# First full version of a macaron block (MoE FFN, rotary attention, MoE FFN) as a hand-synchronised five-engine kernel with per-engine loops

A Trainium2 kernel in raw Bass, reviewed for correctness before it was run.

## The reference

~~~python
import numpy as np
import jax
import jax.numpy as jnp
def _softmax(x, axis=-1):
    return jax.nn.softmax(x, axis=axis)
def _gelu(x):
    return jax.nn.gelu(x, approximate=True)
def _silu(x):
    return jax.nn.silu(x)
def _sigmoid(x):
    return jax.nn.sigmoid(x)
def _layernorm(x, axis=-1, eps=1e-05):
    m = jnp.mean(x, axis=axis, keepdims=True)
    v = jnp.var(x, axis=axis, keepdims=True)
    return (x - m) / jnp.sqrt(v + eps)
def _scatter_add(tgt, idx, src, axis=0):
    return tgt.at[idx].add(src)
def _segment_sum(src, seg, n):
    return jax.ops.segment_sum(src, seg, n)
kernel_name = 'mk_macaron_d1_jaxref_r8_658e68'
def setup_inputs(seed: int=0):
    np.random.seed(seed)
    _w = jnp.asarray
    def _L0_attn_setup():
        import jax, jax.numpy as jnp
        import numpy as np
        D_MODEL = 128
        N_HEADS = 16
        HEAD_DIM = D_MODEL // N_HEADS
        SCALE = HEAD_DIM ** (-0.5)
        def apply_rotary(x):
            seq_len = x.shape[-2]
            freqs = 10000.0 ** (jnp.arange(0, HEAD_DIM, 2.0, dtype=jnp.float32) / HEAD_DIM)
            t = jnp.arange(seq_len, dtype=jnp.float32)
            angles = t[:, None] * freqs[None, :]
            sin = jnp.sin(angles)[None, None]
            cos = jnp.cos(angles)[None, None]
            x1, x2 = (x[..., ::2], x[..., 1::2])
            return jnp.concatenate([x1 * cos - x2 * sin, x2 * cos + x1 * sin], axis=-1)
        key = jax.random.key(seed)
        ks = jax.random.split(key, 5)
        B, T = (2, 256)
        std = D_MODEL ** (-0.5)
        return {'x': jax.random.normal(ks[0], (B, T, D_MODEL), dtype=jnp.float32), 'qkv_w': jax.random.normal(ks[1], (D_MODEL, 3 * D_MODEL), dtype=jnp.float32) * std, 'qkv_b': jnp.zeros((3 * D_MODEL,), dtype=jnp.float32), 'out_w': jax.random.normal(ks[2], (D_MODEL, D_MODEL), dtype=jnp.float32) * std, 'out_b': jnp.zeros((D_MODEL,), dtype=jnp.float32)}
    _L0_attn_in = _L0_attn_setup()
    def _L0_ffn_setup():
        import jax, jax.numpy as jnp
        import numpy as np
        B, T, C = (4, 256, 128)
        E, F, K = (8, 256, 2)
        key = jax.random.key(seed)
        k0, k1, k2, k3 = jax.random.split(key, 4)
        s = lambda d: 1.0 / np.sqrt(d)
        x = jax.random.normal(k0, (B, T, C), dtype=jnp.float32)
        Wr = jax.random.normal(k1, (E, C), dtype=jnp.float32) * s(C)
        W1 = jax.random.normal(k2, (E, 2 * F, C), dtype=jnp.float32) * s(C)
        W2 = jax.random.normal(k3, (E, C, F), dtype=jnp.float32) * s(F)
        return {'x': x, 'Wr': Wr, 'W1': W1, 'W2': W2}
    _L0_ffn_in = _L0_ffn_setup()
    _d = {'L0_attn_x': _L0_attn_in['x'], 'L0_attn_qkv_w': _L0_attn_in['qkv_w'], 'L0_attn_qkv_b': _L0_attn_in['qkv_b'], 'L0_attn_out_w': _L0_attn_in['out_w'], 'L0_attn_out_b': _L0_attn_in['out_b'], 'L0_ffn_Wr': _L0_ffn_in['Wr'], 'L0_ffn_W1': _L0_ffn_in['W1'], 'L0_ffn_W2': _L0_ffn_in['W2']}
    _x0 = _d['L0_attn_x']
    _d['L0_attn_x'] = jax.random.normal(jax.random.fold_in(jax.random.key(seed), 1), (4, 1024, 128), dtype=_x0.dtype)
    del _x0
    return _d
def reference(L0_attn_x, L0_attn_qkv_w, L0_attn_qkv_b, L0_attn_out_w, L0_attn_out_b, L0_ffn_Wr, L0_ffn_W1, L0_ffn_W2):
    def _L0_attn_ref(x, qkv_w, qkv_b, out_w, out_b):
        import jax, jax.numpy as jnp
        import numpy as np
        D_MODEL = 128
        N_HEADS = 16
        HEAD_DIM = D_MODEL // N_HEADS
        SCALE = HEAD_DIM ** (-0.5)
        def apply_rotary(x):
            seq_len = x.shape[-2]
            freqs = 10000.0 ** (jnp.arange(0, HEAD_DIM, 2.0, dtype=jnp.float32) / HEAD_DIM)
            t = jnp.arange(seq_len, dtype=jnp.float32)
            angles = t[:, None] * freqs[None, :]
            sin = jnp.sin(angles)[None, None]
            cos = jnp.cos(angles)[None, None]
            x1, x2 = (x[..., ::2], x[..., 1::2])
            return jnp.concatenate([x1 * cos - x2 * sin, x2 * cos + x1 * sin], axis=-1)
        B, T, D = x.shape
        qkv = x @ qkv_w + qkv_b
        q, k, v = jnp.split(qkv, 3, axis=-1)
        def to_heads(a):
            return a.reshape(B, T, N_HEADS, HEAD_DIM).transpose(0, 2, 1, 3)
        q, k, v = (to_heads(q), to_heads(k), to_heads(v))
        q = apply_rotary(q)
        k = apply_rotary(k)
        scores = jnp.einsum('bhqd,bhkd->bhqk', q, k) * SCALE
        weights = jax.nn.softmax(scores, axis=-1)
        attn = jnp.einsum('bhqk,bhkd->bhqd', weights, v)
        attn = attn.transpose(0, 2, 1, 3).reshape(B, T, D)
        return attn @ out_w + out_b
    def _L0_ffn_ref(x, Wr, W1, W2):
        import jax, jax.numpy as jnp
        import numpy as np
        B, T, C = (4, 256, 128)
        E, F, K = (8, 256, 2)
        Bb, Tt, Cc = x.shape
        flat = x.reshape(-1, Cc)
        N = flat.shape[0]
        logits = flat @ Wr.T
        weights, ids = jax.lax.top_k(logits, K)
        weights = jax.nn.softmax(weights, axis=-1)
        rows = jnp.arange(N)[:, None]
        router_weights = jnp.zeros((N, E), dtype=flat.dtype).at[rows, ids].add(weights)
        h = jnp.einsum('nc,efc->nef', flat, W1)
        val, gate = (h[..., :F], h[..., F:])
        act = val * jax.nn.silu(gate)
        expert_outputs = jnp.einsum('nef,ecf->nec', act, W2)
        out = jnp.einsum('nec,ne->nc', expert_outputs, router_weights)
        return out.reshape(Bb, Tt, Cc)
    x = L0_attn_x
    x = x + 0.5 * _L0_ffn_ref(_layernorm(x, axis=-1), L0_ffn_Wr, L0_ffn_W1, L0_ffn_W2)
    x = x + _L0_attn_ref(_layernorm(x, axis=-1), L0_attn_qkv_w, L0_attn_qkv_b, L0_attn_out_w, L0_attn_out_b)
    x = x + 0.5 * _L0_ffn_ref(_layernorm(x, axis=-1), L0_ffn_Wr, L0_ffn_W1, L0_ffn_W2)
    return x
_drawn_inputs = setup_inputs
def setup_inputs(seed=0):
    import zlib
    import numpy as np
    out = dict(_drawn_inputs(seed))
    spreads = {'L0_attn_qkv_b': (0.0, 0.1), 'L0_attn_out_b': (0.0, 0.1)}
    factors = {}
    for name, (base, spread) in spreads.items():
        noise = np.random.default_rng([zlib.crc32(name.encode()), seed]).standard_normal(out[name].shape)
        drawn = base * np.exp(spread * noise) if base else spread * noise
        out[name] = jnp.asarray(drawn.astype(out[name].dtype))
    for name, factor in factors.items():
        out[name] = (out[name] * factor).astype(out[name].dtype)
    return out
~~~

## The kernel

A first version; none has passed the check yet.

The kernel keeps all 4096 tokens resident in `X` and runs half-weighted MoE, 16-head attention and half-weighted MoE in place, with every engine running its own loop and ordered by counting semaphores. Rotated q and k are split into three bf16 parts stacked on 72 rows, so bf16 matmuls give fp32-grade scores. The negated row maximum enters as three more rows against ones in `K`. Values are padded with ones so that one matmul yields numerator and denominator. Expert matmuls, SiLU, gating and accumulation are pipelined, and the next chunk's norm and routing are placed inside the current chunk.

~~~python
from contextlib import ExitStack
import numpy as np
import concourse.bass as bass
from concourse import mybir
F32 = mybir.dt.float32
BF16 = mybir.dt.bfloat16
U32 = mybir.dt.uint32
I32 = mybir.dt.int32
ALU = mybir.AluOpType
ACT = mybir.ActivationFunctionType
AX_X = mybir.AxisListType.X
P = 128
B, T, D = 4, 1024, 128
H, HD = 16, 8
E, F = 8, 256
N = B * T
EPS = 1e-5
SCALE = float(HD) ** -0.5
CH = 512
TPC = CH // P
NCH = N // CH
CPB = T // CH
NH = B * H
KB = T // P
PARTS = 3
STACK = PARTS * PARTS * HD
ROWS = STACK + PARTS
QG = T // 4
VW = 32
QSLOTS = 4
PSLOTS = 4
NEWTON = 4
def at_least(eng, sem, count):
    if isinstance(count, int) and count <= 0:
        return
    eng.wait_ge(sem, count)
class Order:
    def __init__(self, eng, sem):
        self.eng, self.sem, self.base, self.k = eng, sem, 0, 0
    def start(self, base):
        self.base, self.k = base, 0
    def mark(self, ins):
        self.k += 1
        ins.then_inc(self.sem, 1)
    def wait(self):
        self.eng.wait_ge(self.sem, self.base + self.k)
    def then(self, ins):
        self.mark(ins)
        self.wait()
def steps(eng, count, per, body):
    rounds = count // per
    for u in range(per):
        body(0, u)
    with eng.Fori(1, rounds - 1) as r:
        for u in range(per):
            body(r, u)
    for u in range(per):
        body(rounds - 1, u)
def build(nc, x_in, qkv_w, qkv_b, v_b, out_w, out_b, wr_t, w1_t, w2_t, cos_t, sin_t, out):
    q_stack = nc.dram_tensor("q_stack", (NH, PARTS, HD, T), BF16).ap()
    k_stack = nc.dram_tensor("k_stack", (NH, PARTS, HD, T), BF16).ap()
    o_parts = nc.dram_tensor("o_parts", (NH, P, QG), F32).ap()
    with ExitStack() as ctx:
        def sb(name, shape, dt=F32):
            return ctx.enter_context(nc.sbuf_tensor(name, shape, dt))
        def sem(name):
            return ctx.enter_context(nc.semaphore(name))
        w1 = sb("w1", [P, E, 2 * F])
        w2 = sb("w2", [P, E, F // P, D])
        wr = sb("wr", [P, E])
        wqkv = sb("wqkv", [P, 5, D])
        bqk = sb("bqk", [P, 4])
        bv = sb("bv", [P, D])
        wo = sb("wo", [P, D])
        bo = sb("bo", [P, D])
        cos = sb("cos", [P, T])
        sin = sb("sin", [P, T])
        ident = sb("ident", [P, P])
        identb = sb("identb", [P, P], BF16)
        expert_id = sb("expert_id", [P, E])
        X = sb("X", [P, N // P, D])
        V = sb("V", [P, B, H, KB, HD])
        stats = sb("stats", [P, TPC, 6])
        mv = sb("mv", [P, TPC, 2])
        var = sb("var", [P, TPC])
        half_var = sb("half_var", [P, TPC])
        rstd = sb("rstd", [P, TPC])
        tmp = sb("tmp", [P, TPC])
        xn = sb("xn", [P, 2, TPC, D])
        xnT = sb("xnT", [P, 2, CH])
        logits = sb("logits", [P, TPC, E])
        top = sb("top", [P, TPC, 8])
        top_id = sb("top_id", [P, TPC, 8], U32)
        top_idf = sb("top_idf", [P, TPC, 2])
        gap = sb("gap", [P, TPC])
        tanh_gap = sb("tanh_gap", [P, TPC])
        wt = sb("wt", [P, 2, TPC])
        pick = sb("pick", [P, 2, TPC, E])
        rw = sb("rw", [P, 2, TPC, E])
        sg = sb("sg", [P, 2, CH])
        act = sb("act", [P, 2, 2, CH])
        rot = sb("rot", [P, 2, 2, CH])
        qf = sb("qf", [P, 2, CH])
        rest = sb("rest", [P, 2, CH])
        parts = sb("parts", [P, 2, PARTS, CH], BF16)
        Q = sb("Q", [P, QSLOTS, T], BF16)
        K = sb("K", [P, QSLOTS, T], BF16)
        probs = sb("probs", [P, PSLOTS, T])
        vh = sb("vh", [P, 2, KB, VW])
        mx = sb("mx", [P, 2, 2, KB])
        negm = sb("negm", [P, 2, KB])
        mparts = sb("mparts", [P, 2, PARTS, KB], BF16)
        mrow = sb("mrow", [PARTS * KB, 2, P], BF16)
        ot = sb("ot", [P, 2, QG])
        att = sb("att", [P, CH])
        den = sb("den", [P, CH])
        rden = sb("rden", [P, CH])
        attn = sb("attn", [P, CH])
        ps = ctx.enter_context(nc.psum_tensor("ps", [P, 8, 512], F32))
        hid = [ps[:, 0, :], ps[:, 1, :], ps[:, 2, :], ps[:, 3, :]]
        ypsum = [ps[:, 4 + s, :].rearrange("p (t c) -> p t c", t=TPC) for s in range(2)]
        tpsum = ps[:, 6, :]
        rpsum = ps[:, 7, 0:TPC * E].rearrange("p (t e) -> p t e", t=TPC)
        score = [ps[:, 2 * s:2 * s + 2, :] for s in range(2)]
        maxps = [ps[:, 4 + s, :] for s in range(2)]
        opsum = [ps[:, 6 + s, 0:QG] for s in range(2)]
        mpsum = [ps[0:PARTS * KB, 6 + s, 0:P // 2].bitcast(BF16) for s in range(2)]
        w_loaded = sem("w_loaded")
        x_loaded = sem("x_loaded")
        consts_ready = sem("consts_ready")
        pool_order = sem("pool_order")
        norm_order = sem("norm_order")
        route_order = sem("route_order")
        xn_ready = sem("xn_ready")
        xT_in_psum = sem("xT_in_psum")
        xnT_ready = sem("xnT_ready")
        xnT_used = sem("xnT_used")
        logits_in_psum = sem("logits_in_psum")
        gap_ready = sem("gap_ready")
        tanh_ready = sem("tanh_ready")
        route_ready = sem("route_ready")
        gate_in_psum = sem("gate_in_psum")
        value_in_psum = sem("value_in_psum")
        silu_done = sem("silu_done")
        act_ready = sem("act_ready")
        y_in_psum = sem("y_in_psum")
        acc_done = sem("acc_done")
        qkv_in_psum = sem("qkv_in_psum")
        qkv_read = sem("qkv_read")
        rot_ready = sem("rot_ready")
        rot_sum = sem("rot_sum")
        hi_ready = sem("hi_ready")
        rest_ready = sem("rest_ready")
        mid_ready = sem("mid_ready")
        lo_ready = sem("lo_ready")
        stored = [sem("q_stored"), sem("k_stored")]
        head_loaded = [sem(f"head_loaded{u}") for u in range(QSLOTS)]
        max_in_psum = sem("max_in_psum")
        max_read = sem("max_read")
        max_ready = sem("max_ready")
        mparts_ready = sem("mparts_ready")
        mT_in_psum = sem("mT_in_psum")
        mrow_ready = sem("mrow_ready")
        mrow_loaded = [sem(f"mrow_loaded{u}") for u in range(QSLOTS)]
        vh_ready = sem("vh_ready")
        scores_in_psum = sem("scores_in_psum")
        probs_ready = sem("probs_ready")
        probs_used = sem("probs_used")
        ot_ready = sem("ot_ready")
        ot_stored = [sem(f"ot_stored{s}") for s in range(2)]
        att_loaded = sem("att_loaded")
        attn_ready = sem("attn_ready")
        proj_in_psum = sem("proj_in_psum")
        waits_passed = sem("waits_passed")
        out_stored = sem("out_stored")
        add_order = sem("add_order")
        bias_added = sem("bias_added")
        def alone(eng):
            eng.sem_inc(waits_passed, 1)
        block = ctx.enter_context(nc.Block())
        @block.sync
        def _(sp):
            for c in range(NCH):
                sp.dma_start(X[:, TPC * c:TPC * (c + 1), :],
                             x_in[CH * c:CH * (c + 1), :].rearrange("(t p) d -> p t d", p=P)).then_inc(x_loaded, 16)
                if c == 0:
                    sp.dma_start(wr[:], wr_t).then_inc(w_loaded, 16)
                    sp.dma_start(w1[:], w1_t).then_inc(w_loaded, 16)
                    sp.dma_start(w2[:], w2_t).then_inc(w_loaded, 16)
            sp.dma_start(wqkv[:], qkv_w).then_inc(w_loaded, 16)
            sp.dma_start(bqk[:], qkv_b).then_inc(w_loaded, 16)
            sp.dma_start(bv[:], v_b.to_broadcast((P, D))).then_inc(w_loaded, 16)
            sp.dma_start(wo[:], out_w).then_inc(w_loaded, 16)
            sp.dma_start(bo[:], out_b.to_broadcast((P, D))).then_inc(w_loaded, 16)
            sp.dma_start(cos[:], cos_t).then_inc(w_loaded, 16)
            sp.dma_start(sin[:], sin_t).then_inc(w_loaded, 16)
            def store_parts(r, u):
                for w, stack in ((0, q_stack), (1, k_stack)):
                    sp.wait_ge(lo_ready, 4 * r + 2 * u + w + 1)
                    for i in range(PARTS):
                        dst = stack[bass.ds(r * H, H), i, :, u * CH:(u + 1) * CH]
                        sp.dma_start(dst, parts[:, w, i, :]).then_inc(stored[w], 16)
            steps(sp, NCH, CPB, store_parts)
            for w in range(2):
                sp.wait_ge(stored[w], 16 * PARTS * NCH)
            def load_head(r, u):
                n = QSLOTS * r + u
                at_least(sp, probs_used, KB * (n - QSLOTS + 1))
                for j in range(PARTS):
                    at = j * PARTS * HD
                    sp.dma_start(Q[at:at + PARTS * HD, u, :],
                                 q_stack[bass.ds(n, 1)].rearrange("n i d t -> (n i d) t")).then_inc(head_loaded[u], 16)
                    sp.dma_start(K[at:at + PARTS * HD, u, :],
                                 k_stack[bass.ds(n, 1), j, :, :].to_broadcast((PARTS, HD, T))).then_inc(head_loaded[u], 16)
            def load_mrow(r, u):
                n = QSLOTS * r + u
                sp.wait_ge(mrow_ready, n + 1)
                for i in range(PARTS):
                    sp.dma_start(Q[STACK + i:STACK + i + 1, u, :].rearrange("p (t c) -> p t c", t=KB),
                                 mrow[i * KB:(i + 1) * KB, u % 2, :]).then_inc(mrow_loaded[u], 16)
            def store_o(r, u):
                n = QSLOTS * r + u
                sp.wait_ge(ot_ready, n + 1)
                sp.dma_start(o_parts[bass.ds(n, 1)].rearrange("n p q -> (n p) q"), ot[:, u % 2, :]).then_inc(ot_stored[u % 2], 16)
            def later(r, u, by):
                return r + (u + by) // QSLOTS, (u + by) % QSLOTS
            sp.wait_ge(consts_ready, 3)
            load_head(0, 0)
            load_head(0, 1)
            load_head(0, 2)
            load_mrow(0, 0)
            def head(r, u, load=True, rows=True):
                if not (isinstance(r, int) and r == 0 and u == 0):
                    store_o(*later(r, u, -1))
                if rows:
                    load_mrow(*later(r, u, 1))
                if load:
                    load_head(*later(r, u, 3))
            for u in range(QSLOTS):
                head(0, u)
            with sp.Fori(1, NH // QSLOTS - 1) as r:
                for u in range(QSLOTS):
                    head(r, u)
            last = NH // QSLOTS - 1
            for u in range(QSLOTS):
                head(last, u, load=u < 1, rows=u < 3)
            store_o(last, QSLOTS - 1)
            for s in range(2):
                sp.wait_ge(ot_stored[s], 16 * NH // 2)
            def load_att(r, u):
                c = CPB * r + u
                at_least(sp, proj_in_psum, c)
                for g in range(2):
                    src = o_parts[bass.ds(r * H, H)]
                    at = 32 * (2 * u + g)
                    sp.dma_start(att[:, g * QG:(g + 1) * QG], src[:, at:at + HD, :]).then_inc(att_loaded, 16)
                    sp.dma_start(den[:, g * QG:(g + 1) * QG], src[:, at + HD:at + 2 * HD, :]).then_inc(att_loaded, 16)
            def store_out(c):
                sp.wait_ge(acc_done, E * (NCH + c + 1))
                row = c * CH
                sp.dma_start(out[bass.ds(row, CH), :].rearrange("(t p) d -> p t d", p=P),
                             X[:, bass.ds(c * TPC, TPC), :]).then_inc(out_stored, 16)
            load_att(0, 0)
            load_att(0, 1)
            def tail(r, u):
                load_att(*((r + 1, u)))
                store_out(CPB * r + u)
            with sp.Fori(0, NCH // CPB - 1) as r:
                for u in range(CPB):
                    tail(r, u)
            for u in range(CPB):
                store_out(NCH - CPB + u)
            sp.wait_ge(out_stored, 16 * NCH)
        @block.gpsimd
        def _(pool):
            seq = Order(pool, pool_order)
            seq.then(nc.gpsimd.memset(ident[:], 0.0))
            seq.then(nc.gpsimd.affine_select(out=ident[:], in_=ident[:], compare_op=ALU.not_equal, fill=1.0,
                                             base=0, pattern=[[-1, P]], channel_multiplier=1))
            nc.gpsimd.tensor_copy(identb[:], ident[:]).then_inc(consts_ready, 1)
            for e in range(E):
                seq.mark(nc.gpsimd.memset(expert_id[:, e:e + 1], float(e)))
            seq.then(nc.gpsimd.memset(vh[:], 1.0))
            seq.then(nc.gpsimd.memset(Q[64:96, :, :], 0.0))
            nc.gpsimd.memset(K[64:96, :, :], 1.0).then_inc(consts_ready, 2)
            def split(r, u):
                for w in range(2):
                    z = 4 * r + 2 * u + w
                    pool.wait_ge(rot_ready, z + 1)
                    at_least(pool, mid_ready, z - 1)
                    nc.gpsimd.tensor_tensor(qf[:, w, :], rot[:, w, 0, :], rot[:, w, 1, :], ALU.add).then_inc(rot_sum, 1)
                    pool.wait_ge(rot_sum, z + 1)
                    pool.wait_ge(hi_ready, z + 1)
                    nc.gpsimd.tensor_tensor(rest[:, w, :], qf[:, w, :], parts[:, w, 0, :], ALU.subtract).then_inc(rest_ready, 1)
                    pool.wait_ge(rest_ready, z + 1)
                    pool.wait_ge(mid_ready, z + 1)
                    nc.gpsimd.tensor_tensor(parts[:, w, 2, :], rest[:, w, :], parts[:, w, 1, :], ALU.subtract).then_inc(lo_ready, 1)
            steps(pool, NCH, CPB, split)
            PER = 4
            order0 = seq.base + seq.k
            def max_parts(r, u):
                n = QSLOTS * r + u
                s = u % 2
                seq.start(PER * n + order0)
                pool.wait_ge(max_ready, n + 1)
                at_least(pool, mT_in_psum, n - 1)
                alone(pool)
                seq.then(nc.gpsimd.tensor_scalar(negm[:, 0, :], mx[:, s, 0, :], -1.0, None, ALU.mult))
                alone(pool)
                seq.then(nc.gpsimd.tensor_copy(mparts[:, s, 0, :], negm[:, 0, :]))
                seq.then(nc.gpsimd.tensor_tensor(negm[:, 1, :], negm[:, 0, :], mparts[:, s, 0, :], ALU.subtract))
                alone(pool)
                seq.then(nc.gpsimd.tensor_copy(mparts[:, s, 1, :], negm[:, 1, :]))
                nc.gpsimd.tensor_tensor(mparts[:, s, 2, :], negm[:, 1, :], mparts[:, s, 1, :], ALU.subtract).then_inc(mparts_ready, 1)
            def v_head(r, u):
                n = QSLOTS * r + u
                at_least(pool, probs_used, KB * (n - 1))
                alone(pool)
                nc.gpsimd.tensor_copy(vh[:, u % 2, :, 0:HD],
                                      V[:].rearrange("p b h k d -> p (b h) k d")[:, bass.ds(n, 1), :, :]
                                      .rearrange("p n k d -> p (n k) d")).then_inc(vh_ready, 1)
            pool.wait_ge(qkv_read, 3 * NCH)
            pool.wait_ge(consts_ready, 3)
            def head(r, u):
                v_head(r, u)
                max_parts(r, u)
            steps(pool, NH, QSLOTS, head)
        @block.scalar
        def _(sc):
            def xT_copy(p, k):
                sc.wait_ge(xT_in_psum, p + 1)
                at_least(sc, xnT_used, p - 1)
                nc.scalar.activation(xnT[:, k, :], tpsum, ACT.Copy).then_inc(xnT_ready, 1)
            def tanh_of_gap(f):
                sc.wait_ge(gap_ready, f + 1)
                nc.scalar.activation(tanh_gap[:], gap[:], ACT.Tanh, scale=0.5).then_inc(tanh_ready, 1)
            def ffn_chunk(f, p, k, more):
                for e in range(E):
                    for j in range(2):
                        a = 2 * (E * f + e) + j
                        sc.wait_ge(gate_in_psum, a + 1)
                        at_least(sc, act_ready, a - 1)
                        nc.scalar.activation(sg[:, j, :], hid[2 * j], ACT.Silu).then_inc(silu_done, 1)
                    if more and e == 3:
                        xT_copy(p + 1, 1 - k)
                    if more and e == 5:
                        tanh_of_gap(f + 1)
            def ffn(f0, p0):
                rounds = NCH // CPB
                xT_copy(p0, 0)
                tanh_of_gap(f0)
                for u in range(CPB):
                    ffn_chunk(f0 + u, p0 + u, u, True)
                with sc.Fori(1, rounds - 1) as r:
                    for u in range(CPB):
                        ffn_chunk(f0 + CPB * r + u, p0 + CPB * r + u, u, True)
                for u in range(CPB):
                    ffn_chunk(f0 + NCH - CPB + u, p0 + NCH - CPB + u, u, u < CPB - 1)
            ffn(0, 0)
            def qkv_chunk(r, u):
                xT_copy(NCH + CPB * r + u, u)
                for w in range(2):
                    z = 4 * r + 2 * u + w
                    sc.wait_ge(rot_sum, z + 1)
                    at_least(sc, stored[w], 16 * PARTS * (CPB * r + u))
                    nc.scalar.activation(parts[:, w, 0, :], qf[:, w, :], ACT.Copy).then_inc(hi_ready, 1)
                    sc.wait_ge(rest_ready, z + 1)
                    nc.scalar.activation(parts[:, w, 1, :], rest[:, w, :], ACT.Copy).then_inc(mid_ready, 1)
            steps(sc, NCH, CPB, qkv_chunk)
            def mrow_copy(r, u):
                n = QSLOTS * r + u
                sc.wait_ge(mT_in_psum, n + 1)
                if not (isinstance(r, int) and r == 0 and u < 2):
                    back = (u - 2) % QSLOTS
                    sc.wait_ge(mrow_loaded[back], 16 * PARTS * (r + (1 if u >= 2 else 0)))
                nc.scalar.activation(mrow[:, u % 2, :], mpsum[u % 2], ACT.Copy).then_inc(mrow_ready, 1)
            def o_copy(r, u):
                n = QSLOTS * r + u
                sc.wait_ge(probs_used, KB * (n + 1))
                if not (isinstance(r, int) and r == 0 and u < 2):
                    sc.wait_ge(ot_stored[u % 2], 16 * (2 * r + u // 2))
                nc.scalar.activation(ot[:, u % 2, :], opsum[u % 2], ACT.Copy).then_inc(ot_ready, 1)
            def head(r, u, more=True, first=False):
                n = QSLOTS * r + u
                for kb in range(KB):
                    g = KB * n + kb
                    sc.wait_ge(scores_in_psum, g + 1)
                    at_least(sc, probs_used, g - PSLOTS + 1)
                    nc.scalar.activation(probs[:, kb % PSLOTS, :], score[kb % 2].rearrange("p a b -> p (a b)"),
                                         ACT.Exp, scale=SCALE).then_inc(probs_ready, 1)
                    if kb == 2 and not first:
                        o_copy(r + (u - 1) // QSLOTS, (u - 1) % QSLOTS)
                    if kb == 4 and more:
                        mrow_copy(r + (u + 1) // QSLOTS, (u + 1) % QSLOTS)
            mrow_copy(0, 0)
            for u in range(QSLOTS):
                head(0, u, first=(u == 0))
            with sc.Fori(1, NH // QSLOTS - 1) as r:
                for u in range(QSLOTS):
                    head(r, u)
            for u in range(QSLOTS):
                head(NH // QSLOTS - 1, u, more=u < QSLOTS - 1)
            o_copy(NH // QSLOTS - 1, QSLOTS - 1)
            ffn(NCH, 2 * NCH)
        @block.tensor
        def _(pe):
            def x_transposes(p, k):
                pe.wait_ge(xn_ready, p + 1)
                at_least(pe, xnT_ready, p)
                for t in range(TPC):
                    last = nc.tensor.transpose(tpsum[:, t * P:(t + 1) * P], xn[:, k, t, :], ident[:])
                last.then_inc(xT_in_psum, 1)
            def router(f, p, k):
                pe.wait_ge(xnT_ready, p + 1)
                at_least(pe, gap_ready, f)
                for t in range(TPC):
                    last = nc.tensor.matmul(rpsum[:, t, :], xnT[:, k, t * P:(t + 1) * P], wr[:], start=True, stop=True)
                last.then_inc(logits_in_psum, 1)
            def expert_out(m, e):
                pe.wait_ge(act_ready, 2 * m + 2)
                at_least(pe, acc_done, m - 1)
                s = e % 2
                for t in range(TPC):
                    for j in range(2):
                        last = nc.tensor.matmul(ypsum[s][:, t, :], act[:, s, j, t * P:(t + 1) * P], w2[:, e, j, :],
                                                start=(j == 0), stop=(j == 1))
                last.then_inc(y_in_psum, 1)
            def out_projection(c):
                pe.wait_ge(attn_ready, c + 1)
                for t in range(TPC):
                    last = nc.tensor.matmul(tpsum[:, t * P:(t + 1) * P], attn[:, t * P:(t + 1) * P], wo[:], start=True, stop=True)
                last.then_inc(proj_in_psum, 1)
            def ffn_chunk(f, p, k, more, after_attention, first):
                for e in range(E):
                    m = E * f + e
                    for j in range(2):
                        a = 2 * m + j
                        at_least(pe, silu_done, a - 1)
                        nc.tensor.matmul(hid[2 * j], w1[:, e, F + j * P:F + (j + 1) * P], xnT[:, k, :],
                                         start=True, stop=True).then_inc(gate_in_psum, 1)
                        at_least(pe, act_ready, a - 1)
                        last = nc.tensor.matmul(hid[2 * j + 1], w1[:, e, j * P:(j + 1) * P], xnT[:, k, :],
                                                start=True, stop=True)
                        last.then_inc(value_in_psum, 1)
                    if e == E - 1:
                        pe.wait_ge(value_in_psum, 2 * m + 2)
                        pe.sem_inc(xnT_used, 1)
                    if not (first and e == 0):
                        expert_out(m - 1, (e - 1) % E)
                    if more and after_attention and e == 1:
                        out_projection(f - NCH + 1)
                    if more and e == 3:
                        x_transposes(p + 1, 1 - k)
                    if more and e == 5:
                        router(f + 1, p + 1, 1 - k)
            def ffn(f0, p0):
                rounds = NCH // CPB
                late = f0 > 0
                if late:
                    out_projection(0)
                x_transposes(p0, 0)
                router(f0, p0, 0)
                for u in range(CPB):
                    ffn_chunk(f0 + u, p0 + u, u, True, late, u == 0)
                with pe.Fori(1, rounds - 1) as r:
                    for u in range(CPB):
                        ffn_chunk(f0 + CPB * r + u, p0 + CPB * r + u, u, True, late, False)
                for u in range(CPB):
                    ffn_chunk(f0 + NCH - CPB + u, p0 + NCH - CPB + u, u, u < CPB - 1, late, False)
                expert_out(E * (f0 + NCH) - 1, E - 1)
            pe.wait_ge(w_loaded, 16 * 10)
            pe.wait_ge(consts_ready, 3)
            ffn(0, 0)
            pe.wait_ge(silu_done, 2 * E * NCH)
            pe.wait_ge(act_ready, 2 * E * NCH)
            pe.wait_ge(acc_done, E * NCH)
            def qkv_chunk(r, u):
                c = CPB * r + u
                x_transposes(NCH + c, u)
                pe.wait_ge(xnT_ready, NCH + c + 1)
                for w in range(2):
                    at_least(pe, qkv_read, 3 * c - 2 + w)
                    for i in range(2):
                        last = nc.tensor.matmul(hid[2 * w + i], wqkv[:, 2 * w + i, :], xnT[:, u, :], start=True, stop=True)
                    last.then_inc(qkv_in_psum, 1)
                at_least(pe, qkv_read, 3 * c)
                for t in range(TPC):
                    last = nc.tensor.matmul(ypsum[0][:, t, :], xnT[:, u, t * P:(t + 1) * P], wqkv[:, 4, :], start=True, stop=True)
                last.then_inc(qkv_in_psum, 1)
                pe.wait_ge(qkv_in_psum, 3 * c + 3)
                pe.sem_inc(xnT_used, 1)
            steps(pe, NCH, CPB, qkv_chunk)
            pe.wait_ge(qkv_read, 3 * NCH)
            pe.wait_ge(xnT_ready, 2 * NCH)
            def max_scores(r, u, t):
                n = QSLOTS * r + u
                if t == 0:
                    pe.wait_ge(head_loaded[u], 16 * 2 * PARTS * (r + 1))
                for j in range(2):
                    i = 2 * (KB * n + t) + j
                    at_least(pe, max_read, i - 1)
                    nc.tensor.matmul(maxps[j], Q[0:STACK, u, t * P:(t + 1) * P], K[0:STACK, u, j * CH:(j + 1) * CH],
                                     start=True, stop=True).then_inc(max_in_psum, 1)
            def max_transpose(r, u):
                n = QSLOTS * r + u
                pe.wait_ge(mparts_ready, n + 1)
                at_least(pe, ot_ready, n - 1)
                nc.tensor.transpose(mpsum[u % 2], mparts[:, u % 2, :, :].rearrange("p i t -> p (i t)"),
                                    identb[:]).then_inc(mT_in_psum, 1)
            def key_scores(r, u, kb):
                g = KB * (QSLOTS * r + u) + kb
                if kb == 0:
                    pe.wait_ge(mrow_loaded[u], 16 * PARTS * (r + 1))
                at_least(pe, probs_ready, g - 1)
                for j in range(2):
                    last = nc.tensor.matmul(score[kb % 2][:, j, :], K[0:ROWS, u, kb * P:(kb + 1) * P],
                                            Q[0:ROWS, u, j * CH:(j + 1) * CH], start=True, stop=True)
                last.then_inc(scores_in_psum, 1)
            def weigh_values(r, u, kb):
                n = QSLOTS * r + u
                g = KB * n + kb
                pe.wait_ge(probs_ready, g + 1)
                if kb == 0:
                    pe.wait_ge(mrow_ready, n + 1)
                    pe.wait_ge(vh_ready, n + 1)
                for c in range(4):
                    last = nc.tensor.matmul(opsum[u % 2][32 * c:32 * c + VW, :], vh[:, u % 2, kb, :],
                                            probs[:, kb % PSLOTS, c * QG:(c + 1) * QG],
                                            start=(kb == 0), stop=(kb == KB - 1), skip_group_check=True)
                last.then_inc(probs_used, 1)
            for u in range(2):
                for t in range(KB):
                    max_scores(0, u, t)
            max_transpose(0, 0)
            def head(r, u, maxes=True, row=True, first=False):
                for kb in range(KB):
                    key_scores(r, u, kb)
                    if maxes:
                        max_scores(r + (u + 2) // QSLOTS, (u + 2) % QSLOTS, kb)
                    if kb >= 2:
                        weigh_values(r, u, kb - 2)
                    elif not first:
                        weigh_values(r + (u - 1) // QSLOTS, (u - 1) % QSLOTS, KB - 2 + kb)
                    if kb == 3 and row:
                        max_transpose(r + (u + 1) // QSLOTS, (u + 1) % QSLOTS)
            for u in range(QSLOTS):
                head(0, u, first=(u == 0))
            with pe.Fori(1, NH // QSLOTS - 1) as r:
                for u in range(QSLOTS):
                    head(r, u)
            for u in range(QSLOTS):
                head(NH // QSLOTS - 1, u, maxes=u < 2, row=u < 3)
            for kb in (KB - 2, KB - 1):
                weigh_values(NH // QSLOTS - 1, QSLOTS - 1, kb)
            pe.wait_ge(ot_ready, NH)
            pe.wait_ge(mrow_ready, NH)
            ffn(NCH, 2 * NCH)
        @block.vector
        def _(dve):
            norm, picks = Order(dve, norm_order), Order(dve, route_order)
            LN_OPS = 2 * TPC + 4 + 4 * NEWTON
            ROUTE_OPS = 3 * TPC + 4
            def tile_of(c, t):
                return bass.ds(c * TPC + t, 1)
            def layer_norm(p, c, k):
                norm.start(p * LN_OPS)
                alone(dve)
                for t in range(TPC):
                    norm.mark(nc.vector.bn_stats(stats[:, t, :], X[:, tile_of(c, t), :].rearrange("p a d -> p (a d)")))
                norm.wait()
                alone(dve)
                for t in range(TPC):
                    norm.mark(nc.vector.bn_aggr(mv[:, t, :], stats[:, t, :]))
                norm.wait()
                norm.then(nc.vector.tensor_scalar(var[:], mv[:, :, 1], EPS, None, ALU.add))
                norm.mark(nc.vector.tensor_scalar(half_var[:], var[:], -0.5, None, ALU.mult))
                norm.then(nc.vector.tensor_scalar(tmp[:].bitcast(I32), var[:].bitcast(I32), 1, None, ALU.arith_shift_right))
                norm.then(nc.vector.tensor_scalar(rstd[:].bitcast(I32), tmp[:].bitcast(I32), -1.0, float(0x5F3759DF),
                                                 ALU.mult, ALU.add))
                for _ in range(NEWTON):
                    norm.then(nc.vector.tensor_tensor(tmp[:], rstd[:], rstd[:], ALU.mult))
                    norm.then(nc.vector.tensor_tensor(tmp[:], tmp[:], half_var[:], ALU.mult))
                    norm.then(nc.vector.tensor_scalar(tmp[:], tmp[:], 1.5, None, ALU.add))
                    norm.then(nc.vector.tensor_tensor(rstd[:], rstd[:], tmp[:], ALU.mult))
                at_least(dve, xT_in_psum, p - 1)
                for t in range(TPC):
                    last = nc.vector.tensor_scalar(xn[:, k, t, :], X[:, tile_of(c, t), :].rearrange("p a d -> p (a d)"),
                                                   mv[:, t, 0:1], rstd[:, t:t + 1], ALU.subtract, ALU.mult)
                last.then_inc(xn_ready, 1)
                assert norm.k == LN_OPS, (norm.k, LN_OPS)
            def route(f, k):
                picks.start(f * ROUTE_OPS)
                dve.wait_ge(logits_in_psum, f + 1)
                picks.then(nc.vector.tensor_copy(logits[:], rpsum))
                alone(dve)
                for t in range(TPC):
                    picks.mark(nc.vector.max(top[:, t, :], logits[:, t, :]))
                picks.wait()
                nc.vector.tensor_tensor(gap[:], top[:, :, 0], top[:, :, 1], ALU.subtract).then_inc(gap_ready, 1)
                alone(dve)
                for t in range(TPC):
                    picks.mark(nc.vector.max_index(top_id[:, t, :], top[:, t, :], logits[:, t, :]))
                picks.wait()
                picks.mark(nc.vector.tensor_copy(top_idf[:], top_id[:, :, 0:2]))
                dve.wait_ge(tanh_ready, f + 1)
                picks.mark(nc.vector.tensor_scalar(wt[:, 0, :], tanh_gap[:], 0.25, 0.25, ALU.mult, ALU.add))
                picks.then(nc.vector.tensor_scalar(wt[:, 1, :], tanh_gap[:], -0.25, 0.25, ALU.mult, ALU.add))
                for t in range(TPC):
                    for i in range(2):
                        last = nc.vector.tensor_scalar(pick[:, i, t, :], expert_id[:], top_idf[:, t, i:i + 1],
                                                       wt[:, i, t:t + 1], ALU.is_equal, ALU.mult)
                    picks.mark(last)
                picks.wait()
                nc.vector.tensor_tensor(rw[:, k, :, :], pick[:, 0, :, :], pick[:, 1, :, :], ALU.add).then_inc(route_ready, 1)
                dve.wait_ge(route_ready, f + 1)
                assert picks.k == ROUTE_OPS, (picks.k, ROUTE_OPS)
            def gated(f, e):
                for j in range(2):
                    m = E * f + e
                    a = 2 * m + j
                    dve.wait_ge(value_in_psum, a + 1)
                    dve.wait_ge(silu_done, a + 1)
                    at_least(dve, y_in_psum, m - 1)
                    nc.vector.tensor_tensor(act[:, e % 2, j, :], hid[2 * j + 1], sg[:, j, :], ALU.mult).then_inc(act_ready, 1)
            def accumulate(m, e, c, k):
                dve.wait_ge(y_in_psum, m + 1)
                at_least(dve, acc_done, m)
                for t in range(TPC):
                    xt = X[:, tile_of(c, t), :].rearrange("p a d -> p (a d)")
                    last = nc.vector.scalar_tensor_tensor(out=xt, in0=ypsum[e % 2][:, t, :], scalar=rw[:, k, t, e:e + 1],
                                                          in1=xt, op0=ALU.mult, op1=ALU.add)
                last.then_inc(acc_done, 1)
            def add_attention(c):
                dve.wait_ge(att_loaded, 64 * (c + 1))
                nc.vector.reciprocal(rden[:], den[:]).then_inc(add_order, 1)
                dve.wait_ge(add_order, 2 * c + 1)
                at_least(dve, proj_in_psum, c)
                nc.vector.tensor_tensor(attn[:], att[:], rden[:], ALU.mult).then_inc(attn_ready, 1)
                dve.wait_ge(proj_in_psum, c + 1)
                xs = X[:, bass.ds(c * TPC, TPC), :].rearrange("p t d -> p (t d)")
                nc.vector.tensor_tensor(xs, tpsum, xs, ALU.add).then_inc(add_order, 1)
                dve.wait_ge(add_order, 2 * c + 2)
            def ffn_chunk(r, u, f0, p0, more, first):
                c = CPB * r + u
                f, p, k = f0 + c, p0 + c, u
                for e in range(E):
                    gated(f, e)
                    if e > 0:
                        accumulate(E * f + e - 1, e - 1, c, k)
                    elif not first:
                        accumulate(E * f - 1, E - 1, c - 1, 1 - k)
                    if more and e == 1:
                        if f0 > 0:
                            add_attention(c + 1)
                        layer_norm(p + 1, c + 1, 1 - k)
                    if more and e == 5:
                        route(f + 1, 1 - k)
            def ffn(f0, p0):
                rounds = NCH // CPB
                if f0 > 0:
                    add_attention(0)
                layer_norm(p0, 0, 0)
                route(f0, 0)
                for u in range(CPB):
                    ffn_chunk(0, u, f0, p0, True, u == 0)
                with dve.Fori(1, rounds - 1) as r:
                    for u in range(CPB):
                        ffn_chunk(r, u, f0, p0, True, False)
                for u in range(CPB):
                    ffn_chunk(rounds - 1, u, f0, p0, u < CPB - 1, False)
                accumulate(E * (f0 + NCH) - 1, E - 1, NCH - 1, 1)
            dve.wait_ge(x_loaded, 16 * NCH)
            dve.wait_ge(w_loaded, 16 * 10)
            dve.wait_ge(consts_ready, 3)
            ffn(0, 0)
            dve.wait_ge(acc_done, E * NCH)
            def qkv_chunk(r, u):
                c = CPB * r + u
                layer_norm(NCH + c, c, u)
                for w, sgn in ((0, None), (1, None)):
                    z = 2 * c + w
                    dve.wait_ge(qkv_in_psum, 3 * c + w + 1)
                    at_least(dve, rot_sum, z - 1)
                    at = slice(u * CH, (u + 1) * CH)
                    nc.vector.scalar_tensor_tensor(out=rot[:, w, 0, :], in0=hid[2 * w], scalar=bqk[:, 2 * w:2 * w + 1],
                                                   in1=cos[:, at], op0=ALU.add, op1=ALU.mult)
                    nc.vector.scalar_tensor_tensor(out=rot[:, w, 1, :], in0=hid[2 * w + 1],
                                                   scalar=bqk[:, 2 * w + 1:2 * w + 2],
                                                   in1=sin[:, at], op0=ALU.add, op1=ALU.mult).then_inc(rot_ready, 1)
                    dve.wait_ge(rot_ready, z + 1)
                    dve.sem_inc(qkv_read, 1)
                dve.wait_ge(qkv_in_psum, 3 * c + 3)
                for t in range(TPC):
                    v_at = V[:, bass.ds(r, 1), :, u * TPC + t, :].rearrange("p b h d -> p (b h) d")
                    last = nc.vector.tensor_tensor(v_at, ypsum[0][:, t, :].rearrange("p (h d) -> p h d", h=H),
                                                   bv[:].rearrange("p (h d) -> p h d", h=H), ALU.add)
                last.then_inc(qkv_read, 1)
                for t in range(TPC):
                    xt = X[:, tile_of(c, t), :].rearrange("p a d -> p (a d)")
                    last = nc.vector.tensor_tensor(xt, xt, bo[:], ALU.add)
                last.then_inc(bias_added, 1)
            steps(dve, NCH, CPB, qkv_chunk)
            dve.wait_ge(bias_added, NCH)
            def head_max(r, u):
                n = QSLOTS * r + u
                at_least(dve, mparts_ready, n - 1)
                for t in range(KB):
                    for j in range(2):
                        dve.wait_ge(max_in_psum, 2 * (KB * n + t) + j + 1)
                        nc.vector.tensor_reduce(mx[:, u % 2, j, t:t + 1], maxps[j], AX_X, ALU.max).then_inc(max_read, 1)
                dve.wait_ge(max_read, 2 * KB * (n + 1))
                nc.vector.tensor_tensor(mx[:, u % 2, 0, :], mx[:, u % 2, 0, :], mx[:, u % 2, 1, :], ALU.max)\
                    .then_inc(max_ready, 1)
            steps(dve, NH, QSLOTS, head_max)
            ffn(NCH, 2 * NCH)
_IN = ["x_in", "qkv_w", "qkv_b", "v_b", "out_w", "out_b", "wr_t", "w1_t", "w2_t", "cos_t", "sin_t"]
def rotary_tables():
    half = HD // 2
    freq = (np.float32(10000.0) ** (np.arange(0, HD, 2, dtype=np.float32) / np.float32(HD))).astype(np.float32)
    angle = (np.arange(T, dtype=np.float32)[None, :] * freq[:, None]).astype(np.float64)
    c, s = np.cos(angle).astype(np.float32), np.sin(angle).astype(np.float32)
    cos_t = np.tile(np.concatenate([c, c]), (H, 1))
    sin_t = np.tile(np.concatenate([-s, s]), (H, 1))
    assert cos_t.shape == (H * 2 * half, T)
    return np.ascontiguousarray(cos_t), np.ascontiguousarray(sin_t)
def kernel(L0_attn_x, L0_attn_qkv_w, L0_attn_qkv_b, L0_attn_out_w, L0_attn_out_b, L0_ffn_Wr, L0_ffn_W1, L0_ffn_W2):
    import concourse.bacc as bacc
    from concourse.bass_utils import run_bass_kernel_spmd
    dims = np.arange(D).reshape(H, HD)
    plain = np.concatenate([dims[:, ::2], dims[:, 1::2]], axis=1).ravel()
    swapped = np.concatenate([dims[:, 1::2], dims[:, ::2]], axis=1).ravel()
    columns = np.concatenate([plain, swapped, D + plain, D + swapped, 2 * D + np.arange(D)])
    w = np.asarray(L0_attn_qkv_w)
    b = np.asarray(L0_attn_qkv_b)
    cos_t, sin_t = rotary_tables()
    arrays = {
        "x_in": np.asarray(L0_attn_x).reshape(N, D),
        "qkv_w": w[:, columns].reshape(D, 5, D),
        "qkv_b": b[columns[:4 * D]].reshape(4, D).T,
        "v_b": b[2 * D:].reshape(1, D),
        "out_w": np.asarray(L0_attn_out_w),
        "out_b": np.asarray(L0_attn_out_b).reshape(1, D),
        "wr_t": np.asarray(L0_ffn_Wr).T,
        "w1_t": np.asarray(L0_ffn_W1).transpose(2, 0, 1),
        "w2_t": np.asarray(L0_ffn_W2).reshape(E, D, F // P, P).transpose(3, 0, 2, 1),
        "cos_t": cos_t,
        "sin_t": sin_t,
    }
    arrays = {name: np.ascontiguousarray(a) for name, a in arrays.items()}
    nc = bacc.Bacc("TRN2", target_bir_lowering=False, num_devices=1)
    args = [nc.dram_tensor(name, arrays[name].shape, F32, kind="ExternalInput").ap() for name in _IN]
    out = nc.dram_tensor("out", (N, D), F32, kind="ExternalOutput").ap()
    build(nc, *args, out)
    result = run_bass_kernel_spmd(nc, [arrays], core_ids=[0])
    return result.results[0]["out"].reshape(B, T, D)
~~~

## The check

The check is the build for the chip, then a run in the instruction-level simulator with its race detector on. The run must end, and the outputs must be finite and agree with the reference within bounds. The ways it can end:

A. it passes
B. a data race: two accesses to the same memory (SBUF, PSUM or DRAM) that nothing orders, a PSUM bank conflict among them
C. a semaphore race: a wait that different increments can meet, or an increment or clear that is not ordered with a wait and can change what the wait sees
D. deadlock or hang: instructions wait on each other for ever, whether the build finds the cycle, the simulator stops, or the run times out
E. NaN or inf turns up in an output or on the way
F. wrong values: finite, but they differ from the reference by more than the check allows
G. a read of memory that was never written or still holds another tile's data, or an access out of bounds
H. the build refuses the kernel: no space, an operand or instruction that the hardware rules do not allow, or a check of the builder such as low-precision accumulation
I. the chip stops the program with an error

## The review, before the run

**Space and totals.** SBUF comes to about 160 KB per partition, under the roughly 208 KB usable. There are 58 semaphores. `w_loaded` gets ten DMAs against `16 * 10`. `consts_ready` gets 1+2 against 3, so both increments are needed.

**Order counters.** `LN_OPS` = 8+4+16 = 28 and `ROUTE_OPS` = 12+4 = 16; both match the marks and are asserted. `PER` = 4 matches four `seq.then` calls. `order0` is 2+8+1+1 = 12, the true count. `p` runs 0–23 and `f` runs 0–15 without gaps, so the bases hold across phases.

**FFN pipeline.**
- `hid[2*j]` is reused after `silu_done >= a-1`, which is use a-2. The value bank and `sg` are covered by `act_ready`.
- `act` waits for `y_in_psum >= m-1`, and `ypsum` for `acc_done >= m-1`.
- `xnT` is guarded by `xnT_used >= p-1`, raised only after PE waits for its own value matmuls.
- `accumulate` waits for `acc_done >= m` before rereading `X`.
- Interleaving: PE issues `expert_out(m - 1)` before `out_projection`, transposes and router at e = 1, 3, 5. DVE and ACT reach the matching steps in the same order, so no cycle forms.

**QKV.** `3 * c - 2 + w` and `3 * c` match three `qkv_read` increments per chunk. The sequencer increment follows a wait on `rot_ready`. The norm waits of the next chunk put the V increment before the next one. `parts` is rewritten only after `16 * PARTS * c` on `stored[w]`. Pool's lo write inherits that through `hi_ready`.

**Attention, banks 6 and 7.** `mpsum` and `opsum` share these banks.
- The transpose for head n+1 goes into the bank of head n-1. It waits for `ot_ready >= n`, so that head's copy is done, and it is issued at kb 3, after the group closed at kb 1.
- `weigh_values(n+1, 0)` then waits for `mrow_ready >= n+2`.
- The four column groups sit in four quadrants. By the Trainium skill's PSUM page, a start clears one bank only in the quadrants written, so the four starts do not disturb each other.

**Attention slots.**
- `load_head(n)` waits for `KB*(n-3)`, the full use of head n-4.
- `mrow` reuse: for u≥2 `mrow_loaded[u-2] >= 48(r+1)`, for u<2 `mrow_loaded[u+2] >= 48r`. Both name head n-2.
- `ot_stored` needs `2r + u//2` earlier stores of that parity, which is right.
- `probs` has four slots while PE lags by two.
- SP issues `load_head(n+3)` in step n, and PE needs head n+2 at kb 0 of head n, so loads stay ahead.

**Tail.** `att` and `den` are single buffers, but each reload waits for `proj_in_psum >= c`, after DVE's product was consumed. `store_out` waits for `E*(NCH+c+1)`, and the chunk is not written again.

**Same-engine hazards.** Read-after-write on DVE and Pool always has a wait. Some write-after-read (`rest`, `negm`, `mv`) relies on in-order completion plus a later wait.

**Layout and numerics.**
- The plain and swapped column orders with `[-s, s]` reproduce the rotation, and the bias is added before the multiply.
- `W1` value/gate halves and the `W2` transpose are right. The 0.5 factor is in `wt` (0.25 ± 0.25·tanh).
- The integer seed for rsqrt is inexact in fp32, but four Newton steps repair it.
- `Q` rows 64–95 and `K` rows 64–95 are set before the loads, so rows 72–74 are defined. All score operands are written.
- The remaining value risk is a router near-tie in the second FFN. The three-part split keeps that error small.

**Least trust.** The forms the builder must accept: matmul output at partition 96 (the skill's TensorE page lists 96 as a legal tile start), DMAs whose two sides differ in rank (`att` against `src[:, at:at+HD, :]`), and many register-valued waits in one loop body. Nothing shown forbids them.

A 0.62, B 0.07, C 0.03, D 0.04, E 0.01, F 0.08, G 0.02, H 0.12, I 0.01

Forecast: A

## The result

The version passed the check.

## Why

The version passed on the only run shown. No earlier try and no run with a part removed is shown, so what follows rests on reading the code. The slips named are not run.

**Banks 6 and 7 in attention.** `mpsum` and `opsum` share each bank. In head n, PE issues the transpose for head n+1 at `if kb == 3 and row`, into the bank of head n-1. That head's last `weigh_values` was issued at kb 1. ACT copies it out after its exp of kb 2. `at_least(pe, ot_ready, n - 1)`, called with n+1, demands n finished copies, which is heads 0 to n-1. Without it, PE at kb 3 is only known to be past ACT's exp of kb 1, so the transpose could write a bank that ACT is reading. In the other direction, `pe.wait_ge(mrow_ready, n + 1)` holds back the new values. ACT's program order backs it up, since `mrow_copy(n)` precedes the first exp of head n.

**Operand buffers released by a sequencer increment.** `xnT_used` and two of every three `qkv_read` increments come from `sem_inc`. Each follows a wait on the engine's own completed work: `pe.wait_ge(value_in_psum, 2 * m + 2)`, `pe.wait_ge(qkv_in_psum, 3 * c + 3)` and `dve.wait_ge(rot_ready, z + 1)`. Without the first, the increment could fire while the value matmul still reads `xnT`.

**Several DMAs on one semaphore.** The waits are unambiguous because later DMAs cannot be in flight.
- For `stored[w]`, ACT waits for `16 * PARTS * (CPB * r + u)`. Chunk c's stores need `lo_ready`, which comes after that same ACT step, so only earlier chunks' DMAs can have counted.
- For `att_loaded`, load c waits for `at_least(sp, proj_in_psum, c)`. Projection c-1 needs `attn_ready`, which needs all 64 of its own load. Dropping that line would let two loads mix their increments and overwrite the single `att` and `den`.

**Slots.** `Q` and `K` slot reuse waits for `KB * (n - QSLOTS + 1)`, all value matmuls of head n-4. `mrow` waits for the load of head n-2 in both branches of `r + (1 if u >= 2 else 0)`. `ot` waits for `2 * r + u // 2` stores of its parity.

**Progress.** At e = 1, DVE's product precedes its wait on `proj_in_psum`, and PE reaches `out_projection` with expert 0's output already issued. SP issues `load_att` for chunk c+2 before `store_out(c)`, one step before DVE needs it.

**Values.** `Q` holds all three query parts in each block of 24 rows, and `K` holds one key part per block, so 72 rows give all nine products. Rows 72–74 multiply ones in `K` by the split negated maximum. `K` gets those ones from a memset of rows 64–95, and SP waits for `consts_ready` of 3 before any load over rows 64–71. Padding `vh` with ones puts the denominator in rows 8–31 of each 32-row group, of which `src[:, at + HD:at + 2 * HD, :]` reads rows 8–15.

**Not settled.** The error margin, how near a router tie came to flipping, and which waits are redundant are not shown.

## On a chip

No chip run is shown. The Trainium skill's page "ScalarE: Activation LUTs" gives measured spline errors, up to 165 ULP for exp, and a cost for each table-set switch; accuracy and timing with Silu, Tanh and Exp on hardware are not shown, nor is any near-tie in the second router.

## The review in hindsight

The forecast was right. The deciding step was counting bank ownership in attention: "It waits for `ot_ready >= n`, so that head's copy is done, and it is issued at kb 3, after the group closed at kb 1." Together with the slot counts, this closed the places where a race was likeliest.

One gap is real. The review quotes the running count for `stored[w]` but never asks whether a later DMA's increments could meet an earlier wait. For `att_loaded` it names the wait that settles the question, `proj_in_psum >= c`, but uses it for the buffers alone. On these two semaphores the low chance for C was therefore asserted, not argued. The code answers it: chunk c's stores need `lo_ready`, which lies behind ACT's wait, and each attention load after the first waits for the previous projection.

The same-engine write-after-read cases are named as relying on in-order completion, but no lines are quoted for them. "Least trust" went to operand forms and to register-valued waits in loop bodies. The build accepted them, and reading alone could not have settled that beyond "Nothing shown forbids them."

## What to carry to other kernels

When several DMAs count on one semaphore, check that no later DMA can be issued until the earlier wait has passed or the DMAs it counts have all landed; otherwise its increments can help fill the earlier count before all the earlier data has landed. When two uses share a PSUM bank, write down the owner at each step and find the wait that orders each handover. When a buffer is released by a sequencer increment, look for a wait on the engine's own completed use of the buffer, or an explicit drain after that use, ahead of the increment.
